# Reworking the final MoE combine and layer norm: work shared between ScalarE and VectorE, grouped reciprocal roots, and results kept in the retired expert-weight buffer

A Trainium2 kernel in raw Bass, reviewed for correctness before it was run.

## The reference

~~~python
import numpy as np
import jax
import jax.numpy as jnp
def _softmax(x, axis=-1):
    return jax.nn.softmax(x, axis=axis)
def _gelu(x):
    return jax.nn.gelu(x, approximate=True)
def _silu(x):
    return jax.nn.silu(x)
def _sigmoid(x):
    return jax.nn.sigmoid(x)
def _layernorm(x, axis=-1, eps=1e-05):
    m = jnp.mean(x, axis=axis, keepdims=True)
    v = jnp.var(x, axis=axis, keepdims=True)
    return (x - m) / jnp.sqrt(v + eps)
def _scatter_add(tgt, idx, src, axis=0):
    return tgt.at[idx].add(src)
def _segment_sum(src, seg, n):
    return jax.ops.segment_sum(src, seg, n)
kernel_name = 'mk_prb_d1_jaxref_r8_d171fb'
def setup_inputs(seed: int=0):
    np.random.seed(seed)
    _w = jnp.asarray
    def _L0_attn_setup():
        import jax, jax.numpy as jnp
        import numpy as np
        D_MODEL = 128
        N_HEADS = 16
        N_KV = 4
        HEAD_DIM = D_MODEL // N_HEADS
        SEQ = 256
        BATCH = 2
        CAP = 50.0
        EPS = 1e-05
        THETA = 10000.0
        def _rms_norm(x, eps=EPS):
            return x * jax.lax.rsqrt(jnp.mean(jnp.square(x), axis=-1, keepdims=True) + eps)
        def _rope_cos_sin(seq_len, head_dim, theta=THETA):
            inv_freq = 1.0 / theta ** (jnp.arange(0, head_dim, 2, dtype=jnp.float32) / head_dim)
            freqs = jnp.arange(seq_len, dtype=jnp.float32)[:, None] * inv_freq[None, :]
            return (jnp.cos(freqs)[None, :, None, :], jnp.sin(freqs)[None, :, None, :])
        def _apply_rope(x, cos, sin):
            d = x.shape[-1] // 2
            x1, x2 = (x[..., :d], x[..., d:])
            return jnp.concatenate([x1 * cos - x2 * sin, x2 * cos + x1 * sin], axis=-1).astype(x.dtype)
        key = jax.random.key(seed)
        ks = jax.random.split(key, 5)
        s = 0.02
        return {'x': jax.random.normal(ks[0], (BATCH, SEQ, D_MODEL), dtype=jnp.float32), 'w_q': jax.random.normal(ks[1], (D_MODEL, N_HEADS * HEAD_DIM), dtype=jnp.float32) * s, 'w_k': jax.random.normal(ks[2], (D_MODEL, N_KV * HEAD_DIM), dtype=jnp.float32) * s, 'w_v': jax.random.normal(ks[3], (D_MODEL, N_KV * HEAD_DIM), dtype=jnp.float32) * s, 'w_o': jax.random.normal(ks[4], (N_HEADS * HEAD_DIM, D_MODEL), dtype=jnp.float32) * s}
    _L0_attn_in = _L0_attn_setup()
    def _L0_ffn_setup():
        import jax, jax.numpy as jnp
        import numpy as np
        B, S, D, F, E = (2, 256, 128, 512, 8)
        LN_EPS = 1e-05
        def _layer_norm(x, gamma, beta):
            mu = jnp.mean(x, axis=-1, keepdims=True)
            var = jnp.mean(jnp.square(x - mu), axis=-1, keepdims=True)
            return (x - mu) * jax.lax.rsqrt(var + LN_EPS) * gamma + beta
        key = jax.random.key(seed)
        ks = jax.random.split(key, 8)
        def xavier(k, shape):
            fan_in, fan_out = (shape[-1], shape[-2])
            a = jnp.sqrt(6.0 / (fan_in + fan_out))
            return jax.random.uniform(k, shape, jnp.float32, -a, a)
        return {'tgt': jax.random.normal(ks[0], (B, S, D), jnp.float32), 'Wr': xavier(ks[1], (E, D)), 'br': jnp.zeros((E,), jnp.float32), 'W1': xavier(ks[2], (E, F, D)), 'b1': jnp.zeros((E, F), jnp.float32), 'W2': xavier(ks[3], (E, D, F)), 'b2': jnp.zeros((E, D), jnp.float32), 'gamma': jnp.ones((D,), jnp.float32), 'beta': jnp.zeros((D,), jnp.float32)}
    _L0_ffn_in = _L0_ffn_setup()
    _d = {'L0_attn_x': _L0_attn_in['x'], 'L0_attn_w_q': _L0_attn_in['w_q'], 'L0_attn_w_k': _L0_attn_in['w_k'], 'L0_attn_w_v': _L0_attn_in['w_v'], 'L0_attn_w_o': _L0_attn_in['w_o'], 'L0_ffn_Wr': _L0_ffn_in['Wr'], 'L0_ffn_br': _L0_ffn_in['br'], 'L0_ffn_W1': _L0_ffn_in['W1'], 'L0_ffn_b1': _L0_ffn_in['b1'], 'L0_ffn_W2': _L0_ffn_in['W2'], 'L0_ffn_b2': _L0_ffn_in['b2'], 'L0_ffn_gamma': _L0_ffn_in['gamma'], 'L0_ffn_beta': _L0_ffn_in['beta']}
    _x0 = _d['L0_attn_x']
    _d['L0_attn_x'] = jax.random.normal(jax.random.fold_in(jax.random.key(seed), 1), (16, 512, 128), dtype=_x0.dtype)
    del _x0
    return _d
def reference(L0_attn_x, L0_attn_w_q, L0_attn_w_k, L0_attn_w_v, L0_attn_w_o, L0_ffn_Wr, L0_ffn_br, L0_ffn_W1, L0_ffn_b1, L0_ffn_W2, L0_ffn_b2, L0_ffn_gamma, L0_ffn_beta):
    def _L0_attn_ref(x, w_q, w_k, w_v, w_o):
        import jax, jax.numpy as jnp
        import numpy as np
        D_MODEL = 128
        N_HEADS = 16
        N_KV = 4
        HEAD_DIM = D_MODEL // N_HEADS
        SEQ = 256
        BATCH = 2
        CAP = 50.0
        EPS = 1e-05
        THETA = 10000.0
        def _rms_norm(x, eps=EPS):
            return x * jax.lax.rsqrt(jnp.mean(jnp.square(x), axis=-1, keepdims=True) + eps)
        def _rope_cos_sin(seq_len, head_dim, theta=THETA):
            inv_freq = 1.0 / theta ** (jnp.arange(0, head_dim, 2, dtype=jnp.float32) / head_dim)
            freqs = jnp.arange(seq_len, dtype=jnp.float32)[:, None] * inv_freq[None, :]
            return (jnp.cos(freqs)[None, :, None, :], jnp.sin(freqs)[None, :, None, :])
        def _apply_rope(x, cos, sin):
            d = x.shape[-1] // 2
            x1, x2 = (x[..., :d], x[..., d:])
            return jnp.concatenate([x1 * cos - x2 * sin, x2 * cos + x1 * sin], axis=-1).astype(x.dtype)
        B, S, _ = x.shape
        q = (x @ w_q).reshape(B, S, N_HEADS, HEAD_DIM)
        k = (x @ w_k).reshape(B, S, N_KV, HEAD_DIM)
        v = (x @ w_v).reshape(B, S, N_KV, HEAD_DIM)
        q = _rms_norm(q)
        k = _rms_norm(k)
        cos, sin = _rope_cos_sin(S, HEAD_DIM)
        q = _apply_rope(q, cos, sin)
        k = _apply_rope(k, cos, sin)
        rep = N_HEADS // N_KV
        k = jnp.repeat(k, rep, axis=2)
        v = jnp.repeat(v, rep, axis=2)
        scores = jnp.einsum('bqhd,bkhd->bhqk', q, k) / np.sqrt(HEAD_DIM).astype(np.float32)
        scores = jnp.tanh(scores.astype(jnp.float32) / CAP) * CAP
        causal = jnp.tril(jnp.ones((S, S), dtype=bool))
        scores = jnp.where(causal[None, None], scores, -jnp.inf)
        probs = jax.nn.softmax(scores, axis=-1)
        y = jnp.einsum('bhqk,bkhd->bqhd', probs, v).reshape(B, S, N_HEADS * HEAD_DIM)
        return y @ w_o
    def _L0_ffn_ref(tgt, Wr, br, W1, b1, W2, b2, gamma, beta):
        import jax, jax.numpy as jnp
        import numpy as np
        B, S, D, F, E = (2, 256, 128, 512, 8)
        LN_EPS = 1e-05
        def _layer_norm(x, gamma, beta):
            mu = jnp.mean(x, axis=-1, keepdims=True)
            var = jnp.mean(jnp.square(x - mu), axis=-1, keepdims=True)
            return (x - mu) * jax.lax.rsqrt(var + LN_EPS) * gamma + beta
        logits = jnp.einsum('bsd,ed->bse', tgt, Wr) + br
        top_v, top_i = jax.lax.top_k(logits, 2)
        top_w = jax.nn.softmax(top_v, axis=-1)
        n_exp = logits.shape[-1]
        router_w = jnp.sum(jax.nn.one_hot(top_i, n_exp, dtype=top_w.dtype) * top_w[..., None], axis=-2)
        h = jnp.einsum('bsd,efd->bsef', tgt, W1) + b1
        h = jax.nn.relu(h)
        o = jnp.einsum('bsef,edf->bsed', h, W2) + b2
        tgt2 = jnp.einsum('bsed,bse->bsd', o, router_w)
        return _layer_norm(tgt + tgt2, gamma, beta)
    x = L0_attn_x
    xn = _layernorm(x, axis=-1)
    x = x + _L0_attn_ref(xn, L0_attn_w_q, L0_attn_w_k, L0_attn_w_v, L0_attn_w_o) + _L0_ffn_ref(xn, L0_ffn_Wr, L0_ffn_br, L0_ffn_W1, L0_ffn_b1, L0_ffn_W2, L0_ffn_b2, L0_ffn_gamma, L0_ffn_beta)
    return x
_drawn_inputs = setup_inputs
def setup_inputs(seed=0):
    import zlib
    import numpy as np
    out = dict(_drawn_inputs(seed))
    spreads = {'L0_ffn_br': (0.0, 0.1),
     'L0_ffn_b1': (0.0, 0.1),
     'L0_ffn_b2': (0.0, 0.1),
     'L0_ffn_gamma': (1.0, 0.2),
     'L0_ffn_beta': (0.0, 0.1)}
    factors = {'L0_attn_w_q': 8.0, 'L0_attn_w_k': 8.0, 'L0_attn_w_v': 8.0, 'L0_attn_w_o': 8.0}
    for name, (base, spread) in spreads.items():
        noise = np.random.default_rng([zlib.crc32(name.encode()), seed]).standard_normal(out[name].shape)
        drawn = base * np.exp(spread * noise) if base else spread * noise
        out[name] = jnp.asarray(drawn.astype(out[name].dtype))
    for name, factor in factors.items():
        out[name] = (out[name] * factor).astype(out[name].dtype)
    return out
~~~

## The kernel before

This version passed the check below.

Parts that the change does not touch are left out, as marked.

~~~python
import numpy as np
import concourse.bass as bass
from concourse import mybir
from contextlib import ExitStack
BATCH, SEQ, D = 16, 512, 128
HEADS, KV, HD = 16, 4, 8
REP = HEADS // KV
E, F = 8, 512
P = 128
T = SEQ // P
FC = F // P
QK = (HEADS + KV) * HD
QKV = QK + KV * HD
CAP, EPS, THETA = 50.0, 1e-5, 10000.0
TERMS = 8
ROWS = TERMS * HD
SLOT = 1024
MASKS = 7
SLOTS = 5
TILES = BATCH * T
PICKS = 2
NT = TILES * PICKS + E - 1
LAG, H_LAG = 4, 2
FIRST_MOE, LAST_MOE = 4, 12
PER_BATCH = 18
NSLOT = (LAST_MOE - FIRST_MOE) * PER_BATCH
assert NSLOT >= NT + LAG
X_RING, O_RING = 9, 4
LEAD = X_RING // 2
W_RING, W_LEAD = 4, 1
MISC_RING = 2
HID_CREDIT = 2
T_RING = 3
E_TILES = LAG + NSLOT + W_LEAD
ZERO_ROWS = 10
SCATTERS = TILES * PICKS // (FIRST_MOE * KV)
NEWTON = 11
def diag_slots():
    place = {}
    for pair in range(2):
        first, second = (0, 1) if pair == 0 else (3, 4)
        for a in range(2):
            h = 2 * pair + a
# ... lines 44 to 48 left out
PLACE = diag_slots()
def build_program(nc, x, w_q, w_k, w_v, w_o, b1t, w1t, w2t, wrt, br, b2, gamma, beta, rope, out):
# ... lines 51 to 53 left out
    ALU = mybir.AluOpType
    ACT = mybir.ActivationFunctionType
    X = mybir.AxisListType.X
    ctx = ExitStack()
    with ctx:
        def sb(name, shape, dt=f32):
            return ctx.enter_context(nc.sbuf_tensor(name, shape, dt))
        def sem(name):
            return ctx.enter_context(nc.semaphore(name))
        rows_in = nc.dram_tensor("rows_in", [-(-(NSLOT + LEAD) // ZERO_ROWS) * ZERO_ROWS * P, D], f32).ap()
        rows_out = nc.dram_tensor("rows_out", [NSLOT * P, D], f32).ap()
# ... lines 65 to 138 left out
        tile_f = cut(E_TILES)[0:1]
        rank = cut(PICKS * TILES * E).rearrange("p (e c) -> p e c", e=E)
        tot_b = cut(E * P // 2, bf16).rearrange("p (e c) -> p e c", e=E)
        cut = cuts(big[:, E * F:])
        w1_t = [cut(F) for _ in range(W_RING)]
        cut = cuts()
        xsT = [cut(P) for _ in range(T_RING)]
        hT = [cut(F) for _ in range(T_RING)]
        o_row = [cut(D) for _ in range(O_RING)]
        xs = [cut(D) for _ in range(X_RING)]
        cut = cuts()
        picked = [cut(T * PICKS * D).rearrange("p (t j d) -> p t j d", t=T, j=PICKS) for _ in range(2)]
        u = cut(T * D).rearrange("p (t d) -> p t d", t=T)
        fin = [cut(T * D) for _ in range(2)]
        c_mv = cut(T * 2).rearrange("p (t k) -> p t k", t=T)
        c_ve, c_rstd, c_tmp = cut(T), cut(T), cut(T)
        ps_score = [ctx.enter_context(nc.psum_tensor(f"ps_score{i}", [P, SLOT], f32)) for i in range(2)]
        ps_y = ctx.enter_context(nc.psum_tensor("ps_y", [P, SEQ], f32))
        ps_hid = ctx.enter_context(nc.psum_tensor("ps_hid", [P, F], f32))
        ps_misc = [ctx.enter_context(nc.psum_tensor(f"ps_misc{i}", [P, 512], f32)) for i in range(MISC_RING)]
        x_loaded = [sem(f"x_loaded{i}") for i in range(2)]
        w_loaded, consts_made = sem("w_loaded"), sem("consts_made")
        zeroed, zero_made = sem("zeroed"), sem("zero_made")
        stat_done, aggr_done, mv_ready, ln_chain = sem("stat_done"), sem("aggr_done"), sem("mv_ready"), sem("ln_chain")
        pro_xn, pro_copied = sem("pro_xn"), sem("pro_copied")
        pro_xT_full, pro_xT_done = sem("pro_xT_full"), sem("pro_xT_done")
        pro_lg_full, pro_lg_done = sem("pro_lg_full"), sem("pro_lg_done")
        route, gap_ready, gap_exp, slots_ready = sem("route"), sem("gap_ready"), sem("gap_exp"), sem("slots_ready")
# ... lines 167 to 176 left out
        kT_half, kq_ready = sem("kT_half"), sem("kq_ready")
        score_full, score_free = sem("score_full"), sem("score_free")
        exp_done, mask_done = sem("exp_done"), sem("mask_done")
        pv_done, y_free = sem("pv_done"), sem("y_free")
        den_ready = sem("den_ready")
        xs_loaded = [sem(f"xs_loaded{i}") for i in range(X_RING)]
        w1_loaded = [sem(f"w1_loaded{i}") for i in range(W_RING)]
        hid_full, hid_free = sem("hid_full"), sem("hid_free")
        o_ready = sem("o_ready")
        o_stored = [sem(f"o_stored{i}") for i in range(O_RING)]
        space_clear = sem("space_clear")
        gathered = [sem(f"gathered{i}") for i in range(2)]
        c_chain, combined = sem("c_chain"), sem("combined")
        out_stored = [sem(f"out_stored{i}") for i in range(2)]
        dve_tick, pool_tick = sem("dve_tick"), sem("pool_tick")
        def order(first, last, moe, comb):
            def s(g, k):
                return ("scores", g, k)
            steps = (
                ("normalise_x", s(0, 0), s(0, 1), "slot", ("y_transpose_prev", 2), s(0, 2), "slot", "x_transpose", s(0, 3),
                 ("pv_prev", 3, 0), "slot", ("pv_prev", 3, 1), "slot", s(0, 4), ("qkv", 0), "slot", ("qkv", 1)),
                (s(1, 0), s(1, 1), ("qk_rms", 0), "slot", ("y_transpose_prev", 3), s(1, 2), "slot", s(1, 3), ("pv", 0, 0),
                 ("qk_rms", 1), "slot", ("pv", 0, 1), ("qk_rms", 2), "slot", s(1, 4), ("qk_rms", 3)),
                (s(2, 0), s(2, 1), ("qk_rms", 4), "slot", "y_tok_transpose_prev", s(2, 2), ("split", 0), "slot", s(2, 3),
                 ("pv", 1, 0), ("split", 1), "slot", ("y_transpose", 0), ("pv", 1, 1), ("split", 2), "slot", "out_proj_prev",
                 s(2, 4), ("split", 3), "slot"),
                (s(3, 0), s(3, 1), ("k_transpose", 0), "slot", ("k_transpose", 1), s(3, 2), ("q_transpose", 0), "slot",
                 ("y_transpose", 1), ("q_transpose", 1), s(3, 3), ("pv", 2, 0), "slot", ("q_transpose", 2), ("q_transpose", 3),
                 ("pv", 2, 1), "slot", s(3, 4)))
            out = []
            for g in range(KV):
                for part in steps[g]:
                    if part != "slot" or moe:
                        out.append(part if isinstance(part, tuple) else (part,))
                if comb:
                    out.append(("combine", g))
            if first:
                out = [o for o in out if not o[0].endswith("_prev")]
            if last:
                out = [o for o in out if o[0] not in ("normalise_x", "x_transpose", "qkv", "qk_rms", "split", "k_transpose", "q_transpose")]
            return out
        MISC = ("y_transpose_prev", "y_transpose", "y_tok_transpose_prev", "out_proj_prev", "x_transpose", "qkv",
                "k_transpose", "q_transpose")
        PRE = 9 + 4
        FIRST_USES, MID_USES = (sum(o[0] in MISC for o in order(k, False, False, False)) for k in (True, False))
        SLOT_USES = 1
        LAST_USES = sum(o[0] in MISC for o in order(False, True, False, False))
        MOE_USES = MID_USES + SLOT_USES * PER_BATCH
# ... lines 225 to 231 left out
        EARLY = [(0, k) for k in range(SLOTS)] + [(1, 0), (1, 1)]
        class Misc:
# ... lines 234 to 244 left out
            def drain(self):
                bank = ps_misc[(self.phase + self.k) % MISC_RING]
                self.k += 1
                self.eng.wait_ge(misc_full, self.base + self.k)
                return bank
        block = ctx.enter_context(nc.Block())
        def batches(body):
# ... lines 252 to 256 left out
            yield
        def kind(b):
            number = isinstance(b, int)
            return number and b == 0, number and b == BATCH - 1, not number, number and b >= LAST_MOE
# ... lines 261 to 270 left out
        def _(sp):
# ... lines 272 to 276 left out
            with sp.Fori(1, BATCH // 2) as i:
                for par in range(2):
                    sp.wait_ge(x_loaded[par], i * 16)
                    load(i * 2 + par, par)
            sp.wait_ge(zero_made, 1)
            span = P * ZERO_ROWS
            for n in range(rows_in.shape[0] // span):
                sp.dma_start(rows_in[n * span:(n + 1) * span, :].rearrange("(p r) d -> p (r d)", r=ZERO_ROWS),
                             zero_rows).then_inc(zeroed, 16)
            sp.wait_ge(scattered[0], 16 * TILES)
            sp.dma_start(w2_sb.rearrange("p (k d) -> p k d", d=D), w2t).then_inc(ew_loaded, 16)
            sp.wait_ge(space_clear, 1)
            for k in range(O_RING):
                sp.dma_start(rows_out[k * P:(k + 1) * P, :], o_row[k]).then_inc(o_stored[k], 16)
            for k in range(O_RING):
                sp.wait_ge(o_stored[k], 16)
            def load_rows(n, k):
                sp.dma_start(xs[k % X_RING], rows_in[bass.ds(n * P, P), :]).then_inc(xs_loaded[k % X_RING], 16)
            def load_w1(n, k):
                e = sp.value_load(tile_e[0:1, bass.ds(n + LAG, 1)], min_val=0, max_val=E - 1)
                sp.dma_start(w1_t[k % W_RING], w1t[:, bass.ds(e * F, F)]).then_inc(w1_loaded[k % W_RING], 16)
            sp.wait_ge(scattered[0], 16 * TILES)
            sp.wait_ge(scattered[1], 16 * TILES)
            for n in range(LEAD):
                load_rows(n, n)
            for n in range(-H_LAG, W_LEAD):
                load_w1(n, n)
            with sp.Fori(0, NSLOT // (2 * PER_BATCH)) as i:
                for k in range(2 * PER_BATCH):
                    n = i * (2 * PER_BATCH) + k
                    load_rows(n + LEAD, k + LEAD)
                    sp.wait_ge(o_ready, n + 1)
                    load_w1(n + W_LEAD, k + W_LEAD)
                    sp.dma_start(rows_out[bass.ds(n * P, P), :], o_row[k % O_RING]).then_inc(o_stored[k % O_RING], 16)
            for c in range(BATCH):
                sp.wait_ge(combined, c + 1)
                sp.dma_start(out[c].rearrange("(t p) d -> p t d", p=P),
                             fin[c % 2].rearrange("p (t d) -> p t d", t=T)).then_inc(out_stored[c % 2], 16)
            for par in range(2):
                sp.wait_ge(out_stored[par], 16 * (BATCH // 2))
        @block.gpsimd
        def _(pool):
            nc.gpsimd.memset(ident[:, :], 0.0).then_inc(consts_made, 1)
            nc.gpsimd.memset(before[:, :], 1.0).then_inc(consts_made, 1)
            nc.gpsimd.memset(ones_b[:, :], 1.0).then_inc(consts_made, 1)
            for i in range(2):
                nc.gpsimd.memset(v_aug[i][:, :, :, :], 0.0).then_inc(consts_made, 1)
                nc.gpsimd.memset(kT[i][:, :, :, :], 0.0).then_inc(consts_made, 1)
            nc.gpsimd.iota(rev_e[:, :], pattern=[[-1, E]], base=E, channel_multiplier=0,
                           allow_small_or_imprecise_dtypes=True).then_inc(consts_made, 1)
            nc.gpsimd.iota(slot_nr[:, :], pattern=[[1, E_TILES]], base=-LAG, channel_multiplier=0,
                           allow_small_or_imprecise_dtypes=True).then_inc(consts_made, 1)
            pool.wait_ge(consts_made, 9)
            for i in range(2):
                nc.gpsimd.memset(v_aug[i][:, :, :, HD:HD + 1], 1.0).then_inc(consts_made, 1)
            nc.gpsimd.affine_select(out=ident[:, :], in_=ident[:, :], compare_op=ALU.not_equal, fill=1.0, base=0,
                                    pattern=[[-1, P]], channel_multiplier=1).then_inc(consts_made, 1)
            nc.gpsimd.affine_select(out=before[:, :], in_=before[:, :], compare_op=ALU.is_gt, fill=0.0, base=0,
                                    pattern=[[1, P]], channel_multiplier=-1).then_inc(consts_made, 1)
            pool.wait_ge(consts_made, 13)
            nc.gpsimd.tensor_copy(ident_b[:, :], ident[:, :]).then_inc(consts_made, 1)
            for dst, src in ((w_qkv[:, 0:HEADS * HD], w_q), (w_qkv[:, HEADS * HD:QK], w_k), (w_qkv[:, QK:QKV], w_v),
# ... lines 339 to 344 left out
                             (gb[:, 1, :], beta.rearrange("(o e) -> o e", o=1).broadcast_to([P, D]))):
                pool.dma_start(dst, src).then_inc(w_loaded, 16)
            with pool.Fori(0, BATCH // 2) as i:
                for par in range(2):
                    b = i * 2 + par
                    pool.wait_ge(pro_xn, b * 4 + 4)
                    pool.sem_inc(pool_tick, 1)
                    nc.gpsimd.tensor_copy(xn_all[:, bass.ds(b * (T * D), T * D)],
                                          pro_xn_buf[par].rearrange("p t d -> p (t d)")).then_inc(pro_copied, 1)
            pool.wait_ge(w_loaded, 16 * 12)
            def mask(b, g, unit):
                pool.wait_ge(exp_done, (b * 4 + g) * 2 + (unit + 1))
                pool.sem_inc(pool_tick, 1)
                for s in (0, 1) if unit == 0 else (2, 3, 4):
# ... lines 359 to 369 left out
            def scatter(n):
                t, j = n // PICKS, n % PICKS
                pool.indirect_dma_start(rows_in, bass.IndirectOffsetOnAxis(ap=slot_i[:, j, t:t + 1], axis=0),
                                        xn_all[:, t * D:(t + 1) * D], None).then_inc(scattered[t // (TILES // 2)], 16)
            def gather(c, t):
                for j in range(PICKS):
                    pool.indirect_dma_start(picked[c % 2][:, t, j, :], None, rows_out,
                                            bass.IndirectOffsetOnAxis(ap=oslot_i[:, j, c * T + t:c * T + t + 1], axis=0))\
                        .then_inc(gathered[c % 2], 16)
            def body(b, par):
                first, last, moe, comb = kind(b)
                for g in range(KV):
                    if comb:
                        c = (b - LAST_MOE) * KV + g
                        if c == 0:
                            for k in range(O_RING):
                                pool.wait_ge(o_stored[k], 16 * (NSLOT // O_RING + 1))
                            pool.wait_ge(misc_free, misc_base(LAST_MOE))
                            pool.wait_ge(hid_free, HID_CREDIT + NSLOT)
                        if c >= 2:
                            pool.wait_ge(combined, c - 1)
                    for unit in range(2):
                        mask(b, g, unit)
                        if first and g == 0:
                            if unit == 0:
                                continue
                            pool.wait_ge(slots_ready, 1)
                            pool.wait_ge(zeroed, 16 * (rows_in.shape[0] // (P * ZERO_ROWS)))
                            pool.wait_ge(pro_copied, BATCH)
                            for n in range(SCATTERS):
                                scatter(n)
                        elif not moe and not comb:
                            for n in range(SCATTERS // 2):
# ... lines 403 to 411 left out
        def _(act):
            def take_xT(b, par, first):
                act.wait_ge(pro_xT_full, b + 1)
                if not first:
                    act.wait_ge(pro_lg_full, b - 1)
                nc.scalar.activation(pro_xnT_buf[par], ps_score[par][:, 0:512], ACT.Copy).then_inc(pro_xT_done, 1)
            for b in range(2):
# ... lines 419 to 422 left out
            def tanh(b, g, k):
                n = b * 4 + g
                act.wait_ge(score_full, n * SLOTS + (k + 1))
                if k == 0 and not (kind(b)[0] and g < 2):
                    act.wait_ge(pv_done, n - 1)
                nc.scalar.activation(probs[g % 2][:, k * SLOT:(k + 1) * SLOT], ps_score[(SLOTS * g + k) % 2][:, :],
                                     ACT.Tanh, scale=1.0 / (CAP * HD ** 0.5)).then_inc(score_free, 1)
            def hidden(b, par, s):
                n, k = slot_number(b, s), par * PER_BATCH + s
                e = act.value_load(tile_e[0:1, bass.ds(n + (LAG - H_LAG), 1)], min_val=0, max_val=E - 1)
                act.wait_ge(hid_full, n + 1)
                for c in range(FC):
                    last = nc.scalar.activation(hT[(k - H_LAG) % T_RING][:, c * P:(c + 1) * P], ps_hid[:, c * P:(c + 1) * P],
                                                ACT.Relu, bias=b1_sb[:, bass.ds(e * FC + c, 1)])
                last.then_inc(hid_free, 1)
            def exp(b, g, k0, k1):
                act.wait_ge(score_free, (b * 4 + g) * SLOTS + k1)
                v = probs[g % 2][:, k0 * SLOT:k1 * SLOT]
                nc.scalar.activation(v, v, ACT.Exp, scale=CAP).then_inc(exp_done, 1)
            def body(b, par):
                s, late = 0, []
                def flush():
                    while late:
                        exp(*late.pop())
                for part, *a in order(*kind(b)):
                    if part == "slot":
                        hidden(b, par, s)
                        s += 1
                        flush()
                    if part != "scores":
                        continue
                    if a[1] == 0 or not kind(b)[2]:
                        flush()
                    g, k = a
                    if kind(b)[0] and (g, k) == (1, 0):
                        act.wait_ge(zeroed, 16 * (rows_in.shape[0] // (P * ZERO_ROWS)))
                        act.wait_ge(gap_ready, 1)
                        nc.scalar.activation(gap_e, gap, ACT.Exp).then_inc(gap_exp, 1)
                        act.wait_ge(tile_e_ready, 1)
                    tanh(b, g, k)
                    if k == 1:
                        late.append((b, g, 0, 2))
                    elif k == SLOTS - 1:
                        late.append((b, g, 2, SLOTS))
                flush()
            run = batches(body)
            next(run)
            act.sem_inc(hid_free, HID_CREDIT)
            moe_batches(act, body)
            next(run)
        @block.tensor
        def _(pe):
            pe.wait_ge(consts_made, 14)
            pe.wait_ge(w_loaded, 16 * 12)
            def pro_transpose(b, par, first):
                pe.wait_ge(pro_xn, b * 4 + 4)
                if not first:
                    pe.wait_ge(pro_xT_done, b - 1)
                for t in range(T):
                    last = nc.tensor.transpose(ps_score[par][:, t * P:(t + 1) * P], pro_xn_buf[par][:, t, :], ident[:, :])
                last.then_inc(pro_xT_full, 1)
            def logits(b, par, first):
                if not first:
# ... lines 486 to 502 left out
            logits(BATCH - 1, 1, False)
            pe.wait_ge(pro_lg_done, BATCH)
            def scores(b, g, par, k):
                if not (kind(b)[0] and SLOTS * g + k < 2):
                    pe.wait_ge(score_free, (b * 4 + g) * SLOTS + (k - 1))
                dst = ps_score[(SLOTS * g + k) % 2]
                for (h, i), at in sorted(PLACE.items(), key=lambda it: it[1]):
# ... lines 510 to 579 left out
            def slot(misc, b, par, s, before_it):
                n, k = slot_number(b, s), par * PER_BATCH + s
                e_out = expert_of(n, 0)
                bank = misc.fill()
                pe.wait_ge(xs_loaded[k % X_RING], rounds(b, par, X_RING) + 16 * (k // X_RING + 1))
                nc.tensor.transpose(bank[:, 0:P], xs[k % X_RING], ident[:, :])
                pe.wait_ge(hid_free, HID_CREDIT + 1 - (LAG - H_LAG) + n)
# ... lines 587 to 683 left out
        def _(dve):
            V = nc.vector
# ... lines 686 to 725 left out
            def normalise(b, dst, done):
                for t in range(T):
                    V.tensor_scalar(dst[:, t, :], x_res[:, bass.ds(b * (T * D) + t * D, D)],
                                    mv[:, bass.ds(b * T + t, 1), 0], rstd[:, bass.ds(b * T + t, 1)],
                                    ALU.subtract, ALU.mult).then_inc(done, 1)
            def take_logits(b, par):
                dve.wait_ge(pro_lg_full, b + 1)
                V.tensor_tensor(lg[:, bass.ds(b * T, T), :],
                                ps_score[par][:, 512:512 + T * E].rearrange("p (t e) -> p t e", e=E),
                                br_sb[:, :].unsqueeze(1).broadcast_to([P, T, E]), ALU.add).then_inc(pro_lg_done, 1)
            dve.wait_ge(w_loaded, 16 * 12)
            dve.wait_ge(consts_made, 14)
# ... lines 738 to 751 left out
            def take_qkv(misc, par, half):
# ... lines 753 to 755 left out
                V.tensor_copy(v_aug[par][:, 2 * half:2 * half + 2, :, 0:HD],
                              bank[:, :, QK:QKV].rearrange("p u (g d) -> p u g d", g=KV)).then_inc(misc_free, 1)
            def qk_square(b):
                dve.wait_ge(qk_ready, 2 * b + 2)
                V.tensor_tensor(qk_a[:, :, :, :], qk[:, :, :, :], qk[:, :, :, :], ALU.mult).then_inc(sq_ready, 1)
                dve.wait_ge(sq_ready, b + 1)
                V.tensor_reduce(ms[:, :], qk_a[:, :, :, :].rearrange("p t h d -> p (t h) d"), X, ALU.add).then_inc(ms_ready, 1)
                dve.wait_ge(ms_ready, 2 * b + 1)
                V.tensor_scalar(ms[:, :], ms[:, :], 1.0 / HD, EPS, ALU.mult, ALU.add).then_inc(ms_ready, 1)
            def qk_root(b, parts):
                dve.wait_ge(ms_ready, 2 * b + 2)
                newton(rms_chain, b * NEWTON, ms[:, :], rms[:, :], rms_tmp[:, :], parts)
            by_head = [P, T, HEADS + KV, HD]
            def qk_scale(b):
                dve.wait_ge(rms_chain, b * NEWTON + NEWTON)
                v = qk[:, :, :, :].rearrange("p t h d -> p (t h) d")
                V.tensor_tensor(v, v, rms[:, :].unsqueeze(2).broadcast_to([P, T * (HEADS + KV), HD]), ALU.mult).then_inc(qkn_ready, 1)
                dve.wait_ge(qkn_ready, b + 1)
                V.tensor_tensor(qk_a[:, :, :, :], qk[:, :, :, :], cos2[:, :, :].unsqueeze(2).broadcast_to(by_head),
                                ALU.mult).then_inc(rope_step, 1)
            def qk_rotate(b):
                for half in range(2):
                    o, s = HD // 2 * half, HD // 2 * (1 - half)
                    V.tensor_tensor(qk_b[:, :, :, o:o + HD // 2], qk[:, :, :, s:s + HD // 2],
                                    sin2[:, :, o:o + HD // 2].unsqueeze(2).broadcast_to([P, T, HEADS + KV, HD // 2]),
                                    ALU.mult).then_inc(rope_step, 1)
                dve.wait_ge(rope_step, 3 * b + 3)
                V.tensor_tensor(qk_a[:, :, :, :], qk_a[:, :, :, :], qk_b[:, :, :, :], ALU.add).then_inc(rope_ready, 1)
            qk_rms = (qk_square, lambda b: qk_root(b, (0,)), lambda b: qk_root(b, (1,)), qk_scale, qk_rotate)
            def split_first(b):
                dve.wait_ge(rope_ready, b + 1)
                V.tensor_copy(parts[0][:, :, :, :], qk_a[:, :, :, :]).then_inc(split_ready, 1)
                dve.wait_ge(split_ready, 4 * b + 1)
                V.tensor_tensor(qk_b[:, :, :, :], qk_a[:, :, :, :], parts[0][:, :, :, :], ALU.subtract).then_inc(split_ready, 1)
            def split_rest(b):
                dve.wait_ge(split_ready, 4 * b + 2)
                V.tensor_copy(parts[1][:, :, :, :], qk_b[:, :, :, :]).then_inc(split_ready, 1)
                dve.wait_ge(split_ready, 4 * b + 3)
                V.tensor_tensor(parts[2][:, :, :, :], qk_b[:, :, :, :], parts[1][:, :, :, :], ALU.subtract).then_inc(split_ready, 1)
            def lay_rows(b, which):
                dve.wait_ge(split_ready, 4 * b + (4 if 2 in which else 3))
                for n in which:
                    part = parts[n]
                    c = len(range(n, TERMS, 3))
                    for var in range(2):
                        V.tensor_copy(k_rows[:, :, :, var, n:TERMS:3, :],
                                      part[:, :, HEADS:HEADS + KV, :].unsqueeze(3).broadcast_to([P, T, KV, c, HD])).then_inc(rows_ready, 1)
                    c = min(3, TERMS - 3 * n)
                    V.tensor_copy(q_rows[:, :, :, 3 * n:3 * n + c, :],
                                  part[:, :, 0:HEADS, :].unsqueeze(3).broadcast_to([P, T, HEADS, c, HD])).then_inc(rows_ready, 1)
            split = (split_first, split_rest, lambda b: lay_rows(b, (0, 1)), lambda b: lay_rows(b, (2,)))
            def take_k(misc, par, which):
# ... lines 808 to 816 left out
            def normalise_y(misc, b, g):
# ... lines 818 to 820 left out
                V.tensor_tensor(
                    y_tok[:, :, g * REP * HD:(g + 1) * REP * HD].rearrange("p t (h d) -> p t h d", d=HD),
                    bank[:, :, 0:HD].rearrange("p (t h) d -> p t h d", t=T),
                    den[g % 2][:, :].rearrange("p (t h) -> p t h", t=T).unsqueeze(3).broadcast_to([P, T, REP, HD]),
                    ALU.mult).then_inc(misc_free, 1)
            def add_out(misc, b):
                bank = misc.drain()
                v = x_res[:, bass.ds(b * (T * D), T * D)]
                V.tensor_tensor(v, v, bank[:, :], ALU.add).then_inc(misc_free, 1)
            def expert_of(n, ahead):
                return dve.value_load(tile_e[0:1, bass.ds(n + ahead, 1)], min_val=0, max_val=E - 1)
            def slot(misc, b, par, s):
                n, k = slot_number(b, s), par * PER_BATCH + s
                e_out = expert_of(n, 0)
                bank = misc.drain()
                V.tensor_copy(xsT[k % T_RING], bank[:, 0:P])
                dve.wait_ge(o_stored[k % O_RING], rounds(b, par, O_RING) + 16 * (k // O_RING + 1))
                V.tensor_tensor(o_row[k % O_RING], bank[:, P:2 * P], b2_sb[:, bass.ds(e_out * D, D)], ALU.add).then_inc(misc_free, 1)
                dve.wait_ge(misc_free, misc.base + misc.k)
                V.tensor_tensor(o_row[k % O_RING], o_row[k % O_RING], xs[(k - LAG) % X_RING], ALU.add).then_inc(o_ready, 1)
            C_CHAIN = 5 * T + 3 + NEWTON
            def combine(c):
                base = c * C_CHAIN
                at = [0]
                def link(*many):
                    for ins in many:
                        ins.then_inc(c_chain, 1)
                    at[0] += len(many)
                    dve.wait_ge(c_chain, base + at[0])
                got = picked[c % 2]
                dve.wait_ge(gathered[c % 2], 16 * T * PICKS * (c // 2 + 1))
                w = [weight[:, j, :] for j in range(PICKS)]
                link(*[V.tensor_scalar(u[:, t, :], got[:, t, 0, :], w[0][:, c * T + t:c * T + t + 1], None, ALU.mult) for t in range(T)])
                link(*[V.scalar_tensor_tensor(u[:, t, :], got[:, t, 1, :], w[1][:, c * T + t:c * T + t + 1], u[:, t, :],
                                              ALU.mult, ALU.add) for t in range(T)])
                link(*[V.bn_stats(stats[0][:, t, :], u[:, t, :]) for t in range(T)])
                link(*[V.bn_aggr(c_mv[:, t, :], stats[0][:, t, :]) for t in range(T)])
                link(V.tensor_scalar(c_ve, c_mv[:, :, 1], EPS, None, ALU.add))
                newton(c_chain, base + at[0], c_ve, c_rstd, c_tmp)
                at[0] += NEWTON
                dve.wait_ge(c_chain, base + at[0])
                link(*[V.tensor_scalar(u[:, t, :], u[:, t, :], c_mv[:, t, 0:1], c_rstd[:, t:t + 1], ALU.subtract, ALU.mult) for t in range(T)])
                for k, op in ((0, ALU.mult), (1, ALU.add)):
                    link(V.tensor_tensor(u[:, :, :], u[:, :, :], gb[:, k, :].unsqueeze(1).broadcast_to([P, T, D]), op))
                if c >= 2:
                    dve.wait_ge(out_stored[c % 2], 16 * (c // 2))
                V.tensor_tensor(fin[c % 2], u.rearrange("p t d -> p (t d)"), x_res[:, c * T * D:(c + 1) * T * D],
                                ALU.add).then_inc(combined, 1)
                dve.wait_ge(combined, c + 1)
                assert at[0] == C_CHAIN, at[0]
            misc = Misc(dve, None)
            dve.wait_ge(pro_xT_full, BATCH)
            dve.wait_ge(pro_copied, BATCH)
            normalise(0, xn, xn_ready)
            take(misc, xnT[:, :])
            take_qkv(misc, 0, 0)
            take_qkv(misc, 0, 1)
            for stage in qk_rms + split:
                stage(0)
            take_k(misc, 0, 0)
            take_k(misc, 0, 1)
            for t in range(T):
                take_q(misc, 0, t)
            steps = [0]
            def link(ins):
                ins.then_inc(route, 1)
                steps[0] += 1
                dve.wait_ge(route, steps[0])
            dve.wait_ge(pro_lg_done, BATCH)
            by_e = [P, TILES, E]
            rev = rev_e[:, :].unsqueeze(1).broadcast_to(by_e)
            logits = lg
            for j in range(PICKS):
# ... lines 894 to 897 left out
                link(V.tensor_tensor(oh[:, j, :, :], rev, r_idx.unsqueeze(2).broadcast_to(by_e), ALU.is_equal))
                V.tensor_copy(oh_b[:, :, j * TILES:(j + 1) * TILES], oh[:, j, :, :].rearrange("p t e -> p e t")).then_inc(onehot_ready, 1)
                if j == 0:
                    link(V.scalar_tensor_tensor(lg2.rearrange("p t e -> p (t e)"), oh[:, 0, :, :].rearrange("p t e -> p (t e)"),
                                                -1e30, lg.rearrange("p t e -> p (t e)"), ALU.mult, ALU.add))
                    logits = lg2
            V.tensor_tensor(gap, m12[:, 1, :], m12[:, 0, :], ALU.subtract).then_inc(gap_ready, 1)
            bank = misc.drain()
            V.tensor_copy(tot_b, bank[:, 0:E].unsqueeze(2).broadcast_to([P, E, P])).then_inc(misc_free, 1)
            bank = misc.drain()
            V.tensor_scalar(cnt_i, bank[:, 0:E], float(P - 1), None, ALU.add).then_inc(misc_free, 1)
            dve.wait_ge(misc_free, 11)
            link(V.tensor_scalar(cnt_i, cnt_i, 7, None, ALU.logical_shift_right))
# ... lines 911 to 919 left out
            for half in range(2):
                bank = misc.drain()
                hv = slice(half * E // 2, (half + 1) * E // 2)
                V.tensor_tensor(rank[:, hv, :], bank[:, :].rearrange("p (e c) -> p e c", e=E // 2),
                                start[:, hv].unsqueeze(2).broadcast_to([P, E // 2, P]), ALU.add).then_inc(misc_free, 1)
            dve.wait_ge(misc_free, PRE)
            link(V.tensor_tensor(rank, rank, oh_b, ALU.mult))
# ... lines 927 to 934 left out
            def body(b, par):
# ... lines 936 to 941 left out
                for part, *a in order(first, last, moe, comb):
# ... lines 943 to 959 left out
                    elif part == "split":
                        split[a[0]](b + 1)
                    elif part == "k_transpose":
                        take_k(misc, 1 - par, a[0])
                    elif part == "q_transpose":
                        take_q(misc, 1 - par, a[0])
                        if a[0] == T - 1:
                            dve.wait_ge(misc_free, misc.base + misc.k)
                            dve.sem_inc(kq_ready, 1)
                    elif part == "slot":
                        slot(misc, b, par, s)
                        s += 1
                    elif part == "combine":
                        c = (b - LAST_MOE) * KV + a[0] - 1
                        if c >= 0:
                            combine(c)
                    if first and (part, *a) == ("pv", 0, 1):
                        dve.wait_ge(gap_exp, 1)
                        link(V.tensor_scalar(weight[:, 0, :], gap_e, 1.0, None, ALU.add))
                        link(V.reciprocal(weight[:, 0, :], weight[:, 0, :]))
                        link(V.tensor_tensor(weight[:, 1, :], gap_e, weight[:, 0, :], ALU.mult))
            run = batches(body)
            next(run)
            moe_batches(dve, body)
            next(run)
            b = BATCH - 1
            misc = Misc(dve, b)
            misc.k = LAST_USES
            take_y(b, 3)
            normalise_y(misc, b, 2)
            normalise_y(misc, b, 3)
            take(misc, yT[:, :])
            add_out(misc, b)
            dve.wait_ge(misc_free, misc.base + misc.k)
            combine(BATCH - 1)
def kernel(**inputs):
    import concourse.bacc as bacc
    from concourse.bass_utils import run_bass_kernel_spmd
    nc = bacc.Bacc("TRN2", target_bir_lowering=False, num_devices=1)
    get = {n: np.asarray(a) for n, a in inputs.items()}
    inv_freq = (1.0 / THETA ** (np.arange(0, HD, 2, dtype=np.float32) / np.float32(HD))).astype(np.float32)
    angle = np.arange(SEQ, dtype=np.float32)[:, None] * inv_freq[None, :]
    cos, sin = np.cos(angle), np.sin(angle)
    rope = np.stack([np.concatenate([cos, cos], 1), np.concatenate([-sin, sin], 1)])
    laid = {
        "x": get["L0_attn_x"],
        "w_q": get["L0_attn_w_q"], "w_k": get["L0_attn_w_k"], "w_v": get["L0_attn_w_v"], "w_o": get["L0_attn_w_o"],
# ... lines 1007 to 1014 left out
    args = {n: nc.dram_tensor(f"in_{n}", a.shape, mybir.dt.from_np(a.dtype), kind="ExternalInput").ap() for n, a in laid.items()}
    out = nc.dram_tensor("out_0", (BATCH, SEQ, D), mybir.dt.float32, kind="ExternalOutput").ap()
# ... lines 1017 to 1020 left out
~~~

## The change

The old `combine` ran the whole weighted sum, layer norm and residual add for one batch as a single serial chain on VectorE. The new version splits it. ScalarE scales the second pick and later applies `rstd` and the mean shift, while VectorE sums, takes statistics and finishes with gamma, beta and the residual. The Newton root runs once per group of batches instead of once per batch, following the `GROUPS` and `FINISH` schedule. All sums live in `big`, whose expert weights are dead by then, so the output is stored straight from `u` and the `fin` ring disappears.

~~~diff
--- before.py
+++ after.py
@@ -27,8 +27,11 @@
 assert NSLOT >= NT + LAG
 X_RING, O_RING = 9, 4
 LEAD = X_RING // 2
 W_RING, W_LEAD = 4, 1
+GROUPS = [range(0, 4), range(4, 8), range(8, 12), range(12, 14), range(14, 16)]
+FINISH = {5: [0], 6: [1], 7: [2], 8: [3], 9: [4], 10: [5], 11: [6], 12: [7], 13: [8, 9], 14: [10, 11], 15: [12, 13]}
+assert (BATCH - LAST_MOE) * KV == BATCH
 MISC_RING = 2
 HID_CREDIT = 2
 T_RING = 3
 E_TILES = LAG + NSLOT + W_LEAD
@@ -147,12 +150,11 @@
         o_row = [cut(D) for _ in range(O_RING)]
         xs = [cut(D) for _ in range(X_RING)]
         cut = cuts()
         picked = [cut(T * PICKS * D).rearrange("p (t j d) -> p t j d", t=T, j=PICKS) for _ in range(2)]
-        u = cut(T * D).rearrange("p (t d) -> p t d", t=T)
-        fin = [cut(T * D) for _ in range(2)]
-        c_mv = cut(T * 2).rearrange("p (t k) -> p t k", t=T)
-        c_ve, c_rstd, c_tmp = cut(T), cut(T), cut(T)
+        c_mv = cut(TILES * 2).rearrange("p (t k) -> p t k", k=2)
+        c_ve, c_rstd, c_tmp, c_shift = (cut(TILES) for _ in range(4))
+        u = big[:, :].rearrange("p (t d) -> p t d", d=D)
         ps_score = [ctx.enter_context(nc.psum_tensor(f"ps_score{i}", [P, SLOT], f32)) for i in range(2)]
         ps_y = ctx.enter_context(nc.psum_tensor("ps_y", [P, SEQ], f32))
         ps_hid = ctx.enter_context(nc.psum_tensor("ps_hid", [P, F], f32))
         ps_misc = [ctx.enter_context(nc.psum_tensor(f"ps_misc{i}", [P, 512], f32)) for i in range(MISC_RING)]
@@ -185,10 +187,12 @@
         o_ready = sem("o_ready")
         o_stored = [sem(f"o_stored{i}") for i in range(O_RING)]
         space_clear = sem("space_clear")
         gathered = [sem(f"gathered{i}") for i in range(2)]
-        c_chain, combined = sem("c_chain"), sem("combined")
-        out_stored = [sem(f"out_stored{i}") for i in range(2)]
+        scaled, summed, c_stats, c_mv_ready = sem("scaled"), sem("summed"), sem("c_stats"), sem("c_mv_ready")
+        c_chain, c_rstd_ready, centred = sem("c_chain"), sem("c_rstd_ready"), sem("centred")
+        fin_chain, combined = sem("fin_chain"), sem("combined")
+        out_stored = sem("out_stored")
         dve_tick, pool_tick = sem("dve_tick"), sem("pool_tick")
         def order(first, last, moe, comb):
             def s(g, k):
                 return ("scores", g, k)
@@ -207,10 +211,12 @@
             for g in range(KV):
                 for part in steps[g]:
                     if part != "slot" or moe:
                         out.append(part if isinstance(part, tuple) else (part,))
+                    if comb and part == s(g, 3):
+                        out.append(("finish", g))
                 if comb:
-                    out.append(("combine", g))
+                    out.append(("sum", g))
             if first:
                 out = [o for o in out if not o[0].endswith("_prev")]
             if last:
                 out = [o for o in out if o[0] not in ("normalise_x", "x_transpose", "qkv", "qk_rms", "split", "k_transpose", "q_transpose")]
@@ -309,12 +315,10 @@
                     load_w1(n + W_LEAD, k + W_LEAD)
                     sp.dma_start(rows_out[bass.ds(n * P, P), :], o_row[k % O_RING]).then_inc(o_stored[k % O_RING], 16)
             for c in range(BATCH):
                 sp.wait_ge(combined, c + 1)
-                sp.dma_start(out[c].rearrange("(t p) d -> p t d", p=P),
-                             fin[c % 2].rearrange("p (t d) -> p t d", t=T)).then_inc(out_stored[c % 2], 16)
-            for par in range(2):
-                sp.wait_ge(out_stored[par], 16 * (BATCH // 2))
+                sp.dma_start(out[c].rearrange("(t p) d -> p t d", p=P), u[:, c * T:(c + 1) * T, :]).then_inc(out_stored, 16)
+            sp.wait_ge(out_stored, 16 * BATCH)
         @block.gpsimd
         def _(pool):
             nc.gpsimd.memset(ident[:, :], 0.0).then_inc(consts_made, 1)
             nc.gpsimd.memset(before[:, :], 1.0).then_inc(consts_made, 1)
@@ -385,10 +389,14 @@
                             for k in range(O_RING):
                                 pool.wait_ge(o_stored[k], 16 * (NSLOT // O_RING + 1))
                             pool.wait_ge(misc_free, misc_base(LAST_MOE))
                             pool.wait_ge(hid_free, HID_CREDIT + NSLOT)
+                            for k in range(X_RING):
+                                pool.wait_ge(xs_loaded[k], 16 * len(range(k, NSLOT + LEAD, X_RING)))
+                            for k in range(W_RING):
+                                pool.wait_ge(w1_loaded[k], 16 * sum(m % W_RING == k for m in range(-H_LAG, NSLOT + W_LEAD)))
                         if c >= 2:
-                            pool.wait_ge(combined, c - 1)
+                            pool.wait_ge(summed, c - 1)
                     for unit in range(2):
                         mask(b, g, unit)
                         if first and g == 0:
                             if unit == 0:
@@ -434,8 +442,19 @@
                 for c in range(FC):
                     last = nc.scalar.activation(hT[(k - H_LAG) % T_RING][:, c * P:(c + 1) * P], ps_hid[:, c * P:(c + 1) * P],
                                                 ACT.Relu, bias=b1_sb[:, bass.ds(e * FC + c, 1)])
                 last.then_inc(hid_free, 1)
+            def scale(c):
+                act.wait_ge(gathered[c % 2], 16 * T * PICKS * (c // 2 + 1))
+                for t in range(T):
+                    v = picked[c % 2][:, t, 1, :]
+                    last = nc.scalar.activation(v, v, ACT.Copy, scale=weight[:, 1, c * T + t:c * T + t + 1])
+                last.then_inc(scaled, 1)
+            def centre(c):
+                act.wait_ge(c_rstd_ready, 1 + [c in group for group in GROUPS].index(True))
+                for t in range(c * T, (c + 1) * T):
+                    last = nc.scalar.activation(u[:, t, :], u[:, t, :], ACT.Identity, scale=c_rstd[:, t:t + 1], bias=c_shift[:, t:t + 1])
+                last.then_inc(centred, 1)
             def exp(b, g, k0, k1):
                 act.wait_ge(score_free, (b * 4 + g) * SLOTS + k1)
                 v = probs[g % 2][:, k0 * SLOT:k1 * SLOT]
                 nc.scalar.activation(v, v, ACT.Exp, scale=CAP).then_inc(exp_done, 1)
@@ -448,8 +467,14 @@
                     if part == "slot":
                         hidden(b, par, s)
                         s += 1
                         flush()
+                    step = (b - LAST_MOE) * KV + a[0] if kind(b)[3] and a else -1
+                    if part == "scores" and a[1] == 0:
+                        for c in FINISH.get(step, ()):
+                            centre(c)
+                    if part == "scores" and a[1] == SLOTS - 1 and step >= 1:
+                        scale(step - 1)
                     if part != "scores":
                         continue
                     if a[1] == 0 or not kind(b)[2]:
                         flush()
@@ -469,8 +494,11 @@
             next(run)
             act.sem_inc(hid_free, HID_CREDIT)
             moe_batches(act, body)
             next(run)
+            scale(BATCH - 1)
+            for c in GROUPS[-1]:
+                centre(c)
         @block.tensor
         def _(pe):
             pe.wait_ge(consts_made, 14)
             pe.wait_ge(w_loaded, 16 * 12)
@@ -837,38 +865,41 @@
                 dve.wait_ge(o_stored[k % O_RING], rounds(b, par, O_RING) + 16 * (k // O_RING + 1))
                 V.tensor_tensor(o_row[k % O_RING], bank[:, P:2 * P], b2_sb[:, bass.ds(e_out * D, D)], ALU.add).then_inc(misc_free, 1)
                 dve.wait_ge(misc_free, misc.base + misc.k)
                 V.tensor_tensor(o_row[k % O_RING], o_row[k % O_RING], xs[(k - LAG) % X_RING], ALU.add).then_inc(o_ready, 1)
-            C_CHAIN = 5 * T + 3 + NEWTON
-            def combine(c):
-                base = c * C_CHAIN
-                at = [0]
-                def link(*many):
-                    for ins in many:
-                        ins.then_inc(c_chain, 1)
-                    at[0] += len(many)
-                    dve.wait_ge(c_chain, base + at[0])
-                got = picked[c % 2]
-                dve.wait_ge(gathered[c % 2], 16 * T * PICKS * (c // 2 + 1))
-                w = [weight[:, j, :] for j in range(PICKS)]
-                link(*[V.tensor_scalar(u[:, t, :], got[:, t, 0, :], w[0][:, c * T + t:c * T + t + 1], None, ALU.mult) for t in range(T)])
-                link(*[V.scalar_tensor_tensor(u[:, t, :], got[:, t, 1, :], w[1][:, c * T + t:c * T + t + 1], u[:, t, :],
-                                              ALU.mult, ALU.add) for t in range(T)])
-                link(*[V.bn_stats(stats[0][:, t, :], u[:, t, :]) for t in range(T)])
-                link(*[V.bn_aggr(c_mv[:, t, :], stats[0][:, t, :]) for t in range(T)])
-                link(V.tensor_scalar(c_ve, c_mv[:, :, 1], EPS, None, ALU.add))
-                newton(c_chain, base + at[0], c_ve, c_rstd, c_tmp)
-                at[0] += NEWTON
-                dve.wait_ge(c_chain, base + at[0])
-                link(*[V.tensor_scalar(u[:, t, :], u[:, t, :], c_mv[:, t, 0:1], c_rstd[:, t:t + 1], ALU.subtract, ALU.mult) for t in range(T)])
+            def sum_picks(c):
+                dve.wait_ge(scaled, c + 1)
+                if c == 0:
+                    dve.wait_ge(xs_loaded[0], 16 * len(range(0, NSLOT + LEAD, X_RING)))
+                tiles = range(c * T, (c + 1) * T)
+                for t in tiles:
+                    last = V.scalar_tensor_tensor(u[:, t, :], picked[c % 2][:, t % T, 0, :], weight[:, 0, t:t + 1],
+                                                  picked[c % 2][:, t % T, 1, :], ALU.mult, ALU.add)
+                last.then_inc(summed, 1)
+                dve.wait_ge(summed, c + 1)
+                for t in tiles:
+                    last = V.bn_stats(stats[0][:, t % T, :], u[:, t, :])
+                last.then_inc(c_stats, 1)
+                dve.wait_ge(c_stats, c + 1)
+                for t in tiles:
+                    last = V.bn_aggr(c_mv[:, t, :], stats[0][:, t % T, :])
+                last.then_inc(c_mv_ready, 1)
+                dve.wait_ge(c_mv_ready, c + 1)
+            def group_root(i):
+                v = slice(GROUPS[i][0] * T, (GROUPS[i][-1] + 1) * T)
+                base = i * (NEWTON + 1)
+                V.tensor_scalar(c_ve[:, v], c_mv[:, v, 1], EPS, None, ALU.add).then_inc(c_chain, 1)
+                dve.wait_ge(c_chain, base + 1)
+                newton(c_chain, base + 1, c_ve[:, v], c_rstd[:, v], c_tmp[:, v])
+                dve.wait_ge(c_chain, base + 1 + NEWTON)
+                V.scalar_tensor_tensor(c_shift[:, v], c_mv[:, v, 0], -1.0, c_rstd[:, v], ALU.mult, ALU.mult).then_inc(c_rstd_ready, 1)
+            def finish(c):
+                dve.wait_ge(centred, c + 1)
+                v = u[:, c * T:(c + 1) * T, :]
                 for k, op in ((0, ALU.mult), (1, ALU.add)):
-                    link(V.tensor_tensor(u[:, :, :], u[:, :, :], gb[:, k, :].unsqueeze(1).broadcast_to([P, T, D]), op))
-                if c >= 2:
-                    dve.wait_ge(out_stored[c % 2], 16 * (c // 2))
-                V.tensor_tensor(fin[c % 2], u.rearrange("p t d -> p (t d)"), x_res[:, c * T * D:(c + 1) * T * D],
-                                ALU.add).then_inc(combined, 1)
-                dve.wait_ge(combined, c + 1)
-                assert at[0] == C_CHAIN, at[0]
+                    V.tensor_tensor(v, v, gb[:, k, :].unsqueeze(1).broadcast_to([P, T, D]), op).then_inc(fin_chain, 1)
+                    dve.wait_ge(fin_chain, 2 * c + k + 1)
+                V.tensor_tensor(v, v, x_res[:, c * T * D:(c + 1) * T * D].rearrange("p (t d) -> p t d", t=T), ALU.add).then_inc(combined, 1)
             misc = Misc(dve, None)
             dve.wait_ge(pro_xT_full, BATCH)
             dve.wait_ge(pro_copied, BATCH)
             normalise(0, xn, xn_ready)
@@ -968,12 +999,18 @@
                             dve.sem_inc(kq_ready, 1)
                     elif part == "slot":
                         slot(misc, b, par, s)
                         s += 1
-                    elif part == "combine":
+                    elif part == "finish":
+                        for c in FINISH.get((b - LAST_MOE) * KV + a[0], ()):
+                            finish(c)
+                    elif part == "sum":
                         c = (b - LAST_MOE) * KV + a[0] - 1
                         if c >= 0:
-                            combine(c)
+                            sum_picks(c)
+                        for i, group in enumerate(GROUPS):
+                            if group[-1] == c:
+                                group_root(i)
                     if first and (part, *a) == ("pv", 0, 1):
                         dve.wait_ge(gap_exp, 1)
                         link(V.tensor_scalar(weight[:, 0, :], gap_e, 1.0, None, ALU.add))
                         link(V.reciprocal(weight[:, 0, :], weight[:, 0, :]))
@@ -990,9 +1027,12 @@
             normalise_y(misc, b, 3)
             take(misc, yT[:, :])
             add_out(misc, b)
             dve.wait_ge(misc_free, misc.base + misc.k)
-            combine(BATCH - 1)
+            sum_picks(BATCH - 1)
+            group_root(len(GROUPS) - 1)
+            for c in GROUPS[-1]:
+                finish(c)
 def kernel(**inputs):
     import concourse.bacc as bacc
     from concourse.bass_utils import run_bass_kernel_spmd
     nc = bacc.Bacc("TRN2", target_bir_lowering=False, num_devices=1)
~~~

## The check

The check is the build for the chip, then a run in the instruction-level simulator with its race detector on. The run must end, and the outputs must be finite and agree with the reference within bounds. The ways it can end:

A. it passes
B. a data race: two accesses to the same memory (SBUF, PSUM or DRAM) that nothing orders, a PSUM bank conflict among them
C. a semaphore race: a wait that different increments can meet, or an increment or clear that is not ordered with a wait and can change what the wait sees
D. deadlock or hang: instructions wait on each other for ever, whether the build finds the cycle, the simulator stops, or the run times out
E. NaN or inf turns up in an output or on the way
F. wrong values: finite, but they differ from the reference by more than the check allows
G. a read of memory that was never written or still holds another tile's data, or an access out of bounds
H. the build refuses the kernel: no space, an operand or instruction that the hardware rules do not allow, or a check of the builder such as low-precision accumulation
I. the chip stops the program with an error

## The review, before the run

**Reuse of `big` (highest risk).** `u` covers 64 tiles × 128 = 8192 columns. Batches 0–7 fall on `w2_sb` (E*F = 4096), batches 8–11 on `w1_t` (4 × 512), and batches 12–15 on old `xn_all` columns.
- PE's last `w2_sb` reads end before VectorE drains the last slot's bank.
- PE's `w1_t` reads end before `hid_free` reaches `HID_CREDIT + NSLOT`, which Pool awaits.
- The prefetched load m = 144 has no consumer. Loads run over m = -2..144, and the new Pool wait counts `range(-H_LAG, NSLOT + W_LEAD)`, the same set. The unroll of 36 is divisible by 4, so ring indices agree.
- `xs_loaded`: rows 0..147 over 9 rings, and 36 is divisible by 9. Ring 0 gets 17 loads, matching `len(range(0, 148, 9))`.
- Order then runs Pool wait, gather, `gathered`, ACT `scale`, `scaled`, `sum_picks`. The scatter reads of `xn_all` are behind SP's `scattered` waits.

**Scratch overlay.** `picked` takes 2048 columns, `c_mv` 128 and the four vectors 256, ending at 2432. That is exactly where `xs` begins (384 + 1536 + 512). The statistics lie over `o_row`, whose stores Pool awaits. VectorE's extra `xs_loaded[0]` wait looks redundant but is reachable.

**`picked` ring.** ACT rewrites pick 1 in place after the full `gathered` count. VectorE reads both picks after `scaled`. Pool refills after `summed >= c - 1`, that is after `sum_picks(c-2)`. The increment sits on the last of four in-order VectorE instructions, a pattern `slot` already uses for `xsT`.

**Counts.**
- `scaled`: steps 1..15 give c = 0..14, and the tail gives 15.
- `centred`: `FINISH` lists 0..13 in order, the tail adds 14 and 15; `finish(c)` waits c + 1.
- `c_rstd_ready`: roots come at the ends of steps 4, 8, 12 and 14, then in the tail. First centres come at steps 5, 9, 13 and 15, then in the tail.
- `c_chain`: 12 per group, base `i * (NEWTON + 1)`.
- `fin_chain`: 2 per batch, waited at 2c + k + 1.
- `out_stored`: 16 DMAs, one wait for the full 256.

**Deadlock.** The doubtful place is `centre` running before `flush()` at k = 0, so the exp of step s-1, slots 2–4, waits for VectorE to end step s-1.
- VectorE in step s-1 needs only PV of step s-2, whose exps were flushed at ACT step s-1, k = 0.
- Its `sum_picks(s-2)` needs `scale(s-2)` at ACT step s-1, k = 4, already issued.
- That scale needs gather(s-2), which follows mask(s-2), which needs exps flushed at step s-1, k = 0.
- Pool's `summed` wait at step s-2 refers to VectorE's end of step s-3.
- `finish` follows `s(g, 3)` and needs only the centre from the start of the same ACT step.
- Every edge points to an earlier step or to an earlier point of the same step. In the tail, `exp(15, 3, 2, 5)` is flushed before `scale(15)`.

**VectorE read-after-write.** The Trainium skill page on VectorE says back-to-back dependent instructions need a semaphore. `summed`, `c_stats`, `c_mv_ready`, `c_chain` and `fin_chain` each have a wait before the dependent instruction. `stats[0]` is reused only after `c_mv_ready`.

**Residual.** `finish` runs no earlier than the old `combine`. Batches 14 and 15 finish after the last `add_out` and its `misc_free` wait.

**Operands and numerics.** The skill page on ScalarE allows per-partition scale and bias pointers; `c_rstd` and `c_shift` columns are [P, 1] f32. `u*rstd + (-mean*rstd)` equals the old subtract-then-multiply up to rounding. The weight index is the absolute tile and the `picked` index is `t % T`; both are right. Every `c_mv` and `c_ve` column used is written first.

**Control flow.** On ACT, `step` is -1 for symbolic batches. `step` is used only for scores, where `a[0]` is the group. "finish" and "sum" add no misc-bank use.

Least trusted: the `big` overlay, because parts of its layout are not shown, followed by the ACT stall in `centre`.

A 86%, B 5%, C 1%, D 3%, E 0.5%, F 2%, G 0.5%, H 1.5%, I 0.5%.
Forecast: A.

## The result

The version passed the check.

## Why

The pass agrees with the orderings in the code. No earlier try and no run with a part left out is shown, so each slip named below is not run.

**Sums in `big`.** One batch of `u` is 4 × 128 = 512 columns. The cut `cuts(big[:, E * F:])` puts `w1_t` at columns 4096 to 6143, which are batches 8 to 11. Before its first gather Pool waits on `o_stored`, `misc_free`, `hid_free`, every `xs_loaded` and every `w1_loaded`. The path from there to the first write of `u` is `gathered`, ACT's `scale`, `scaled`, then `sum_picks`.

The `w1_loaded` counts are exact. The loads run over m = -2..144, 147 in all: 37 each on rings 0, 2 and 3, and 36 on ring 1. With this wait the trailing loads are ordered before the writes of `u`.

**Scratch.** `picked`, `c_mv` and the four vectors take 2048 + 128 + 256 = 2432 columns. That equals 384 + 1536 + 512, where `xs` starts. The last columns lie over `o_row`, whose stores Pool awaits: 37 per ring, and 16 × 37 = 592 = `16 * (NSLOT // O_RING + 1)`.

**`picked` ring.** Pool refills the buffer of c - 2 after `pool.wait_ge(summed, c - 1)`. That count is reached by `sum_picks(c - 2)`, the last reader of both picks. Waiting on `scaled` instead would let a gather overwrite what VectorE still reads.

**Scale and shift.** `group_root` waits for `base + 1 + NEWTON` before it forms `c_shift`, and `c_rstd_ready` is raised by that last instruction. One wait in `centre` therefore covers `c_rstd` and `c_shift`. Each group has its own columns, so a later root never rewrites what ACT reads.

**Progress.** In ACT's order `centre` at step s, k = 0 stands before the `flush()` that issues the last exp of step s - 1, except where step s opens a batch: there the closing `flush()` of the previous `body` has already issued it. When it needs a new root, that root stands at the end of VectorE's step s - 1.
- That root needs `sum_picks(s - 2)`, which needs `scale(s - 2)`. ACT issues it at step s - 1, k = 4, before this `centre`.
- The PV work of VectorE's step s - 1 belongs to step s - 2, whose exps were all flushed no later than ACT's step s - 1, k = 0.

The roots fall at the ends of steps 4, 8, 12 and 14 and in the tail. The first `centre` of each group comes at steps 5, 9, 13 and 15 and in the tail. With a group's first batch one step earlier in `FINISH`, for instance batch 0 at step 4, ACT would wait for a root that needs ACT's own later `scale(3)`, a deadlock.

**Numerics.** `u * rstd + (-mean * rstd)` is the old subtract and multiply up to rounding.

**Not settled.** The width of `big`, the place of `w2_sb`, Pool's gather loop and most of PE's `slot` are left out. The run also does not show which waits are needed: VectorE's own `xs_loaded[0]` wait looks redundant, because the gather chain already covers it.

## On a chip

No chip run is shown. The Trainium skill's VectorE page reports stale reads on silicon when a Vector instruction uses the result of the one just before it without a semaphore; the printed code has a wait at each such step of the new chain, and the lines of `newton` are left out. The `last.then_inc(...)` lines also rely on earlier instructions of the same engine being complete when the last one is, which the simulator accepted and no chip run here confirms.

## The review in hindsight

The forecast was right. The step that decided it was the trace of `centre` ahead of `flush()`: each thing it found VectorE's step s - 1 to need was placed at an earlier point of ACT's order, which is what separates a stall from a deadlock. The recounts of `w1_loaded`, the 2432-column overlay and the group semaphores covered the other large risks as far as the printed code goes.

Three details were imprecise.
- "The prefetched load m = 144 has no consumer" appears to undercount. `hidden` reads `tile_e` at `n + (LAG - H_LAG)` and `load_w1` reads it at `n + LAG`, so the hidden layer computed at slot n is on the weights of m = n - 2. The last slot, 143, then uses m = 141, and 142, 143 and 144 all go unused. PE's lines that would settle this are left out. The wait counts every load, so the verdict stands.
- "The statistics lie over `o_row`" leaves out that the last 128 columns of `picked` lie over `o_row[0]` too. The same `o_stored` waits cover them.
- The `flush()` at k = 0 issues the last exp of the step before only inside a batch. At steps 4, 8 and 12 the closing `flush()` of the previous `body` has done so already, which is earlier and leaves the argument intact.

## What to carry to other kernels

When results move into a buffer whose old contents are retired, count every load into it, prefetches without a consumer included, and wait for all of them, and for the last readers of the old contents, before the first new write. When a serial chain is split over two engines, write both instruction orders down and check that each wait points to something the other engine can reach without this engine's later work. Giving each group its own columns removes a class of reuse hazards at small cost. When a ring's reader changes, move the refill's wait to the last reader.
